# A change to a kernel

A Trainium2 kernel in raw Bass. Each change is traced through the code before it is run; then its result is given, and at the end why.

## The inputs

From the reference program:

~~~python
kernel_name = 'mk_adaln_ffn_d1_seqx_r4_5d9366'
~~~

The reference program's inputs, by name, type and shape:

~~~text
x: float32 [8, 256, 256]
cond_256: float32 [8, 64]
L0_cond_q_right: float32 [4, 64]
L0_cond_spectral_gate: float32 [1, 1, 1, 64]
L0_ffn_router_w: float32 [256, 8]
L0_ffn_router_b: float32 [8]
L0_ffn_w1: float32 [8, 256, 2048]
L0_ffn_b1: float32 [8, 2048]
L0_ffn_w2: float32 [8, 1024, 256]
L0_ffn_b2: float32 [8, 256]
~~~

## The kernel

This version passes the check below. Parts that the changes do not touch are left out, as marked.

~~~python
import concourse.bass as bass
from concourse import mybir
from contextlib import ExitStack
def adaln_moe_ffn_kernel(nc, x, cond, q_right, gate, router_w, router_b, w1, b1, w2, b2, out):
    F32 = mybir.dt.float32
    F32R = mybir.dt.float32r
    BF16 = mybir.dt.bfloat16
    F16 = mybir.dt.float16
    I32 = mybir.dt.int32
    ALU = mybir.AluOpType
    ACT = mybir.ActivationFunctionType
    AX = mybir.AxisListType
    P = 128
    BATCH, SEQ, DIM = x.shape
    TOK = BATCH * SEQ
    NB = TOK // P
    NE = router_w.shape[1]
    HID = w2.shape[1]
    QC = 4
    COLS = 32
    GROUPS = P // COLS
    QD = DIM // QC
    KH = DIM // P
    JH = QD // KH
    NC = HID // P
    ITEM = 512
    NSUB = ITEM // P
    SIZES = (256, 288, 320, 352, 384, 512)
    BLOCKS = [(size + P - 1) // P for size in SIZES]
    SPARE = TOK // ITEM - 1
    TAB = NE + SPARE
    UNIT = 1024
    W1U = KH * 2 * HID // UNIT
    W2U = HID // P * DIM // UNIT
    CPU1 = NC // W1U
    RING = 3
    CARRIED = NC + 1 - RING
    YB = 3
    BANK = (0, 1, 1, 0)
    PLACE = (0, 0, 1, 1)
    SIG_RING = 4
    BIG = 4096
    EPS = 1e-8
    x_flat = x.rearrange("b s d -> (b s) d")
    out_flat = out.rearrange("b s d -> (b s) d")
    x_rows = nc.dram_tensor("x_rows", (TOK, DIM), F32, kind="Internal").ap()
    ctx = ExitStack()
    with ctx:
        def sb(name, cols, dt=F32, rows=P):
            return ctx.enter_context(nc.sbuf_tensor(name, [rows, cols], dt))
        def ps(name):
            return ctx.enter_context(nc.psum_tensor(name, [P, 512], F32))
        def sem(name):
            return ctx.enter_context(nc.semaphore(name))
# ... lines 55 to 62 left out
        x_rot = x_tok
        sig = arena[:, 0:SIG_RING * ITEM].rearrange("p (c t) -> p c t", c=SIG_RING)
        u32 = arena[:, SIG_RING * ITEM:8 * ITEM].rearrange("p (c t) -> p c t", c=8 - SIG_RING)
        x_t = sb("x_t", NB * DIM)[:, :].rearrange("p (k t) -> p k t", k=KH)
# ... lines 67 to 71 left out
        work = sb("work", NB * P)
        logits_t = sb("logits_t", ITEM)
        y_out = [sb(f"y_out{b}", NSUB * DIM) for b in range(YB)]
        b1_t = sb("b1_t", P)
# ... lines 76 to 79 left out
        ident = sb("ident", P)
        iota = sb("iota", P)
        lower = sb("lower", P, BF16)
        ones16 = sb("ones16", P, BF16)
        ones = sb("ones", P)
# ... lines 85 to 88 left out
        spare_at = sb("spare_at", NE)
# ... lines 90 to 92 left out
        def early(rows, cols):
            taken[0] += cols
            return b2_all[0:rows, taken[0] - cols:taken[0]]
        q_rows = sb("q_rows", QD, rows=13)
        b1_rows = early(P, P)
# ... lines 98 to 110 left out
        iota16 = sb("iota16", P, BF16)
        wr = sb("wr", KH * NE)
        wr_rot = sb("wr_rot", KH * COLS)
        rb_rows = sb("rb_rows", 1)
        still = sb("still", ITEM, BF16)
        mx = sb("mx", NB)
        rank = sb("rank", NB, I32)
        in_row = sb("in_row", NE, BF16)
        e_steps = sb("e_steps", NB)
        oh = sb("oh", NB * NE, BF16)
        sm = sb("sm", 8 * NE)
        slot_q = sb("slot_q", NB, I32)
        slot_r = sb("slot_r", NB, I32)
        q16 = sb("q16", NB, BF16)
        r_f = sb("r_f", NB)
        idx_f = sb("idx_f", TAB * NSUB)
        def part(a, at, cols):
            return a[:, at:at + cols]
        TS = TAB * NSUB
        eq, cum, pos, ahead = (part(work, a * NB * NE, NB * NE) for a in range(4))
        slot_oh = part(work, 4 * NB * NE, NB * P // 2).bitcast(F16).rearrange("p (n r) -> p n r", n=NB)
        q_oh = sb("q_oh", NB * TS, F16)
        ct = sb("ct", NE * 8)
        pair = [[ps(f"{ag}{b}_ps") for ag in "ag"] for b in range(RING)]
        y_ps = [ps(f"y{h}_ps") for h in range(2)]
        xk_ps = pair[RING - 1]
        turn_ps = pair[0] + pair[1]
        early_ps, late_ps = y_ps
        consts_ready = sem("consts_ready")
        pool_chain = sem("pool_chain")
        dve_chain = sem("dve_chain")
        q_loaded = sem("q_loaded")
        wr_loaded = sem("wr_loaded")
        rb_loaded = sem("rb_loaded")
        b1_loaded = sem("b1_loaded")
# ... lines 146 to 158 left out
        b1_turned = sem("b1_turned")
        b1_t_done = sem("b1_t_done")
        x_turned = sem("x_turned")
        x_t_done = sem("x_t_done")
        x_t_done_v = sem("x_t_done_v")
        logits_t_ready = sem("logits_t_ready")
        logits_t_done = sem("logits_t_done")
        logits_ready = sem("logits_ready")
        in_row_ready = sem("in_row_ready")
        q_oh_ready = sem("q_oh_ready")
        ranks_ready = sem("ranks_ready")
        slots_ready = sem("slots_ready")
        idx_summed = sem("idx_summed")
        idx_ready = sem("idx_ready")
        s_idx_ready = sem("s_idx_ready")
        ctrl_ready = sem("ctrl_ready")
        rot_x_ready = sem("rot_x_ready")
        x_rot_done = sem("x_rot_done")
        x_rows_written = sem("x_rows_written")
# ... lines 178 to 181 left out
        gathered = [sem(f"gathered{s}") for s in range(NSUB)]
# ... lines 183 to 201 left out
        def f_size(w):
            return w & 7
        def f_expert(w):
            return (w >> 4) & (NE - 1)
        def load_last(eng):
            return eng.value_load(ctrl[0:1, 0:1], min_val=NE - 1, max_val=TAB - 1)
        def if_blocks(eng, word, body):
            with eng.If(f_size(word) < BLOCKS.index(3)):
                body(2)
            with eng.Else():
                with eng.If(f_size(word) < BLOCKS.index(4)):
                    body(3)
                with eng.Else():
                    body(4)
        def word_register(eng, name):
            return eng.alloc_register(name)
        def load_word(eng, register, i):
            eng.reg_load(register, ctrl[0:1, 1 + i:2 + i])
        def this_word(eng, register):
            return eng.snap(register, min_val=0, max_val=127)
        def spare_expert(eng, i):
            return f_expert(eng.value_load(ctrl[0:1, 1 + i:2 + i], min_val=0, max_val=127))
        def wrapped(c, i):
            return i + (2 if c >= CARRIED else 1)
        @block.sync
        def _(sp):
            sp.dma_start(q_rows[0:8, :], cond).then_inc(q_loaded, 16)
            sp.dma_start(q_rows[12:13, :], gate.rearrange("a b c j -> (a b c) j")).then_inc(q_loaded, 16)
            xv = x_flat.rearrange("(p n) d -> p n d", p=P)
            for g in range(4):
                sp.dma_start(x_tok[:, 4 * g:4 * g + 4, :], xv[:, 4 * g:4 * g + 4, :]).then_inc(x_loaded[g], 16)
            def load_w1(e, u):
                dst = w1_raw[:, u * UNIT:(u + 1) * UNIT].rearrange("p (b f) -> p b f", b=2 * KH)
                sp.dma_start(dst, w1_v[e, :, :, u * 256:(u + 1) * 256]).then_inc(w1_loaded[u], 16)
            def load_w2(e, h):
                dst = w2_raw[:, h * UNIT:(h + 1) * UNIT].rearrange("p (c d) -> p c d", d=DIM)
                sp.dma_start(dst, w2_v[e, h]).then_inc(w2_loaded[h], 16)
            def load_tile(i, e):
                for u in range(W1U):
                    sp.wait_ge(w1_split[u], i)
                    load_w1(e, u)
                for h in range(W2U):
                    sp.wait_ge(w2_split, i)
                    load_w2(e, h)
            for u in range(W1U):
                load_w1(0, u)
            for h in range(W2U):
                load_w2(0, h)
            for s in range(NSUB):
                sp.wait_ge(gathered[s], 16)
            sp.dma_start(b2_all[:, :], b2.rearrange("e d -> (e d)").partition_broadcast(P)).then_inc(b2_loaded, 16)
            for e in range(1, NE):
                load_tile(e, e)
            sp.wait_ge(ctrl_ready, 1)
            last_tile = load_last(sp)
            for i in range(NE, TAB):
                with sp.If(last_tile >= i):
                    load_tile(i, spare_expert(sp, i))
        @block.gpsimd
        def _(pool):
# ... lines 262 to 281 left out
            nc.gpsimd.iota(iota16[:, :], pattern=[[1, P]], base=0, channel_multiplier=0,
                           allow_small_or_imprecise_dtypes=True).then_inc(consts_ready, 1)
            nc.gpsimd.iota(tok_1[:, :], pattern=[[1, NB]], base=1, channel_multiplier=NB,
                           allow_small_or_imprecise_dtypes=True).then_inc(consts_ready, 1)
            nc.gpsimd.affine_select(out=lower[:, :], in_=ones16[:, :], compare_op=ALU.is_ge, fill=0.0,
                                    base=-1, pattern=[[1, P]], channel_multiplier=-1).then_inc(consts_ready, 1)
            nc.gpsimd.iota(spare_at[:, :], pattern=[[-ITEM, NE]], base=(NE - 1) * ITEM, channel_multiplier=0,
                           allow_small_or_imprecise_dtypes=True).then_inc(consts_ready, 1)
            for m, size in enumerate(SIZES[:-1]):
                last = nc.gpsimd.memset(sizes[:, m:m + 1], float(size))
            last.then_inc(consts_ready, 1)
            row_bound = pool.to_reg(TOK - 1)
            def gather(i):
                for s in range(NSUB):
                    nc.gpsimd.indirect_dma_start(
                        out=xg[:, s * DIM:(s + 1) * DIM], out_offset=None, in_=x_rows,
                        in_offset=bass.IndirectOffsetOnAxis(ap=g_idx[:, i * NSUB + s:i * NSUB + s + 1], axis=0),
                        bounds_check=row_bound, oob_is_err=False).then_inc(gathered[s], 16)
            def wait_gathered(i):
                for s in range(2, NSUB):
                    pool.wait_ge(gathered[s], (i + 1) * 16)
            def fetch(i):
                for s in range(NSUB):
                    nc.gpsimd.indirect_dma_start(
                        out=y_out[i % YB][:, s * DIM:(s + 1) * DIM], out_offset=None, in_=x_flat,
                        in_offset=bass.IndirectOffsetOnAxis(ap=g_idx[:, i * NSUB + s:i * NSUB + s + 1], axis=0),
                        bounds_check=row_bound, oob_is_err=False).then_inc(x_fetched[i % YB], 16)
            pool.wait_ge(x_rows_written, 4 * 16)
            pool.wait_ge(idx_ready, 1)
            def scatter_block(i, s):
                nc.gpsimd.indirect_dma_start(
                    out=out_flat,
                    out_offset=bass.IndirectOffsetOnAxis(ap=s_idx[:, i * NSUB + s:i * NSUB + s + 1], axis=0),
                    in_=y_out[i % YB][:, s * DIM:(s + 1) * DIM], in_offset=None,
                    bounds_check=row_bound, oob_is_err=False).then_inc(scattered[i % YB], 16)
            def scatter(i):
                for s in (0, 3, 1, 2):
                    if PLACE[s] == 0:
                        pool.wait_ge(y_done[BANK[s]], i + 2)
                    scatter_block(i, s)
            def wait_scattered(i):
                pool.wait_ge(scattered[i % YB], (i // YB + 1) * NSUB * 16)
# ... lines 324 to 345 left out
            def end_blocks(blocks):
                pool.wait_ge(last_added, 1)
                for s in range(1, min(blocks, 3)):
                    scatter_block(NE - 1, s)
                pool.wait_ge(last_added, 2)
                scatter_block(NE - 1, 0)
                if blocks == NSUB:
                    pool.wait_ge(last_added, 3)
                    scatter_block(NE - 1, 3)
                for i in range(NE - YB, NE - 1):
                    wait_scattered(i)
                pool.wait_ge(scattered[(NE - 1) % YB], ((NE - 1) // YB * NSUB + blocks) * 16)
# ... lines 358 to 369 left out
        @block.scalar
        def _(act):
            act.dma_start(q_rows[8:12, :], q_right).then_inc(q_loaded, 16)
            act.dma_start(wr[:, :], router_w.rearrange("(m k) e -> m (k e)", k=KH)).then_inc(wr_loaded, 16)
            act.wait_ge(pool_chain, 1)
            for g in range(GROUPS):
                act.dma_start(rb_rows[g * COLS:g * COLS + NE, :], router_b.rearrange("(e o) -> e o", o=1))\
                    .then_inc(rb_loaded, 16)
            act.dma_start(b1_rows[:, :], b1.rearrange("e (c f) -> (e c) f", f=P)).then_inc(b1_loaded, 16)
            for f in (0, 1, 2, 3, 4, 6):
                if f == 0:
                    act.wait_ge(sums_ready, 1)
                    nc.scalar.activation(nrm[:, 4:8], nrm[:, 0:4], ACT.Sqrt).then_inc(roots_ready, 1)
                act.wait_ge(x_turned, f + 1)
                nc.scalar.activation(x_t[:, f % 2, (f // 2) * 512:(f // 2 + 1) * 512], turn_ps[f % 4][:, :], ACT.Copy)\
                    .then_inc(x_t_done, 1)
            def w1_hi_part(i, u):
                act.wait_ge(w1_loaded[u], (i + 1) * 16)
                if i > 0:
                    act.wait_ge(a_done, (i - 1) * NC + CPU1 * (u + 1))
                nc.scalar.activation(w1_hi[:, u * UNIT:(u + 1) * UNIT], w1_raw[:, u * UNIT:(u + 1) * UNIT], ACT.Copy)\
                    .then_inc(w1_hi_done[u], 1)
            def w2_hi_part(i):
                for h in range(W2U):
                    act.wait_ge(w2_loaded[h], (i + 1) * 16)
                if i > 0:
                    act.wait_ge(mm2_done, i)
                nc.scalar.activation(w2_hi[:, :], w2_raw[:, :], ACT.Copy).then_inc(w2_hi_done, 1)
            w1_hi_part(0, 0)
            act.wait_ge(rb_loaded, GROUPS * 16)
            act.wait_ge(logits_t_ready, 1)
            nc.scalar.activation(logits_t[:, :], xk_ps[0][:, :], ACT.Identity, bias=rb_rows[:, 0:1])\
                .then_inc(logits_t_done, 1)
            x_rows_v = x_rows.rearrange("(p n) d -> p n d", p=P)
            for b in range(NB // 2):
                act.wait_ge(rot_x_ready, b + 1)
                nc.scalar.activation(x_rot[:, 2 * b:2 * b + 2, :], turn_ps[b % 4][:, :].rearrange("p (n d) -> p n d", n=2),
                                     ACT.Copy).then_inc(x_rot_done, 1)
                if b % 2 == 1:
                    act.wait_ge(x_rot_done, b + 1)
                    act.dma_start(x_rows_v[:, 2 * b - 2:2 * b + 2, :], x_rot[:, 2 * b - 2:2 * b + 2, :])\
                        .then_inc(x_rows_written, 16)
                if b == 0:
                    act.wait_ge(b1_turned, 1)
                    nc.scalar.activation(b1_t[:, :], early_ps[:, 0:P], ACT.Copy).then_inc(b1_t_done, 1)
                if b == 2:
                    w1_hi_part(0, 1)
            for u in range(2, W1U):
                w1_hi_part(0, u)
            act.sem_inc(sig_done[NC - 2], 1)
            act.sem_inc(sig_done[NC - 1], 1)
            nc.scalar.activation(table_warm[:, :], ones[:, 0:1], ACT.Sigmoid)
            w2_hi_part(0)
            def split_x(i, n):
                for k in range(KH):
                    act.wait_ge(xg_turned, i * KH + (k + 1))
                    nc.scalar.activation(xr_hi[:, k * ITEM:k * ITEM + n], xk_ps[k][:, 0:n], ACT.Copy)\
                        .then_inc(xr_hi_done[k], 1)
            def gates(i, e, c, n):
                act.wait_ge(g_done, i * NC + (c + 1))
                if c >= SIG_RING:
                    act.wait_ge(pair_free[c - SIG_RING], wrapped(c - SIG_RING, i))
                elif i > 0:
                    act.wait_ge(pair_free[c + SIG_RING], wrapped(c + SIG_RING, i - 1))
                else:
                    act.wait_ge(x_rows_written, 4 * 16)
                nc.scalar.activation(sig[:, c % SIG_RING, 0:n], pair[c % RING][1][:, 0:n], ACT.Sigmoid,
                                     bias=b1_t[:, bass.ds(e * (2 * NC) + (NC + c), 1)]).then_inc(sig_done[c], 1)
            def hi_u(i, c, n):
                act.wait_ge(pair_free[c], wrapped(c, i))
                nc.scalar.activation(u_hi[:, c * ITEM:c * ITEM + n], u32[:, c % (8 - SIG_RING), 0:n], ACT.Copy)\
                    .then_inc(u_hi_done, 1)
# ... lines 442 to 468 left out
        def _(dve):
            count = [0]
            def link(ins):
                count[0] += 1
                ins.then_inc(dve_chain, 1)
                dve.wait_ge(dve_chain, count[0])
            V = nc.vector
# ... lines 476 to 499 left out
            def signed(sgn, r0):
                for k in range(KH):
                    last = V.tensor_tensor(p4[:, k], sgn[:, :].rearrange("p (e m) -> p e m", m=QC),
                                           q3[:, k, r0:r0 + 4].unsqueeze(1).to_broadcast([P, 16, QC]), ALU.mult)
                return last
# ... lines 505 to 533 left out
            def spread(cf, mat, ready):
                c3 = cf[:, :].rearrange("p (k c) -> p k c", k=KH)
                link(V.tensor_tensor(c3, c3, nrm[:, 0:2].unsqueeze(2).to_broadcast([P, KH, QC]), ALU.mult))
                for k in range(KH):
                    V.tensor_tensor(mat[:, k * P:(k + 1) * P].rearrange("p (c j) -> p c j", c=QC),
                                    mask_j[:, :].unsqueeze(1).to_broadcast([P, QC, JH]),
                                    c3[:, k].unsqueeze(2).to_broadcast([P, QC, JH]), ALU.mult).then_inc(ready, 1)
            spread(coef_t, rot_t, rot_t_ready)
            spread(coef, rot, rot_ready)
            dve.wait_ge(wr_turned, 1)
            V.tensor_copy(wr_rot[:, :].rearrange("p (k e) -> p k e", k=KH)[:, :, 0:NE],
                          late_ps[:, 256:256 + KH * NE].rearrange("p (k e) -> p k e", k=KH)).then_inc(wr_ready, 1)
            for f in (5, 7):
                dve.wait_ge(x_turned, f + 1)
                V.tensor_copy(x_t[:, f % 2, (f // 2) * 512:(f // 2 + 1) * 512], turn_ps[f % 4][:, :])\
                    .then_inc(x_t_done_v, 1)
            dve.wait_ge(consts_ready, 8)
            V.tensor_scalar(rev[:, :], iota[:, 0:NE], -1.0, float(NE), ALU.mult, ALU.add)
            def w1_lo_part(i, u):
                dve.wait_ge(w1_hi_done[u], i + 1)
                V.tensor_tensor(w1_lo[:, u * UNIT:(u + 1) * UNIT], w1_raw[:, u * UNIT:(u + 1) * UNIT],
                                w1_hi[:, u * UNIT:(u + 1) * UNIT].bitcast(F32), ALU.subtract)\
                    .then_inc(w1_split[u], 1)
            def w2_lo_part(i):
                dve.wait_ge(w2_hi_done, i + 1)
                V.tensor_tensor(w2_lo[:, :], w2_raw[:, :],
                                w2_hi[:, :].bitcast(F32), ALU.subtract).then_inc(w2_split, 1)
            w1_lo_part(0, 0)
            en = "p (e n) -> p e n"
            ne = "p (e n) -> p n e"
            lg4 = late_ps[:, :].rearrange("p (j g z) -> p g j z", j=NB // GROUPS, g=GROUPS)[:, :, :, 0:NE]
            mx3 = mx[:, :].rearrange("p (g j) -> p g j", g=GROUPS)
            eq_en = eq[:, :].rearrange(en, n=NB)
            rev_en = rev[:, :].unsqueeze(2).to_broadcast([P, NE, NB])
            oh_en = oh[:, :].rearrange(en, n=NB)
            cum_en = cum[:, :].rearrange(en, n=NB)
            pos_en = pos[:, :].rearrange(en, n=NB)
            ahead_en = ahead[:, :].rearrange(en, n=NB)
            cnt, base, til, spare_end, spare_from, delta = (sm[:, a * NE:(a + 1) * NE] for a in range(6))
            dve.wait_ge(logits_ready, 1)
            link(V.tensor_reduce(mx3, lg4, AX.X, ALU.max))
            link(V.tensor_tensor(eq[:, :].rearrange("p (e g j) -> p g j e", e=NE, g=GROUPS), lg4,
                                 mx3.unsqueeze(3).to_broadcast([P, GROUPS, NB // GROUPS, NE]), ALU.is_ge))
            link(V.tensor_tensor(eq_en, eq_en, rev_en, ALU.mult))
            link(V.tensor_reduce(mx[:, :], eq[:, :].rearrange(ne, n=NB), AX.X, ALU.max))
            link(V.tensor_tensor(oh_en, rev_en, mx[:, :].unsqueeze(1).to_broadcast([P, NE, NB]), ALU.is_equal))
            with nc.allow_low_precision("counts up to 16"):
                V.tensor_reduce(in_row[:, :], oh_en, AX.X, ALU.add).then_inc(in_row_ready, 1)
            rows_before = xk_ps[1][:, 0:NE]
            totals = xk_ps[1][:, NE:2 * NE]
            link(V.tensor_tensor_scan(cum[:, :], ones[:, :], oh[:, :], 0.0, ALU.mult, ALU.add))
            V.tensor_scalar(e_steps[:, :], mx[:, :], -float(NSUB), float(NE * NSUB), ALU.mult, ALU.add)
            link(V.scalar_tensor_tensor(base, cum_en[:, :, NB - 1], 1.0, in_row[:, :], ALU.add, ALU.subtract))
            over = ct[:, 0:NE * SPARE].rearrange("p (e m) -> p e m", e=NE)
            dve.wait_ge(ranks_ready, 1)
            link(V.tensor_tensor(base, rows_before, base, ALU.subtract))
            V.tensor_copy(cnt, totals)
            V.scalar_tensor_tensor(over, totals.unsqueeze(2).to_broadcast([P, NE, SPARE]), 1.0 / ITEM,
                                   iota[:, 1:SPARE + 1].unsqueeze(1).to_broadcast([P, NE, SPARE]),
                                   ALU.mult, ALU.is_gt)
            link(V.tensor_tensor(pos_en, cum_en, base.unsqueeze(2).to_broadcast([P, NE, NB]), ALU.add))
            link(V.tensor_reduce(til, over, AX.X, ALU.add))
            link(V.tensor_tensor_scan(spare_end, ones[:, 0:NE], til, 0.0, ALU.mult, ALU.add))
            link(V.tensor_tensor(spare_from, spare_end, til, ALU.subtract))
            link(V.scalar_tensor_tensor(delta, spare_from, float(ITEM), spare_at[:, :], ALU.mult, ALU.add))
            link(V.scalar_tensor_tensor(ahead_en, pos_en, float(ITEM), delta.unsqueeze(2).to_broadcast([P, NE, NB]),
                                        ALU.is_ge, ALU.mult))
            link(V.tensor_tensor(pos[:, :], pos[:, :], ahead[:, :], ALU.add))
            link(V.tensor_tensor(pos[:, :], pos[:, :], oh[:, :], ALU.mult))
            with nc.allow_low_precision("whole numbers up to 2047"):
                link(V.tensor_reduce(rank[:, :], pos[:, :].rearrange(ne, n=NB), AX.X, ALU.add))
            V.tensor_single_scalar(slot_q[:, :], rank[:, :], 7, ALU.arith_shift_right)
            link(V.tensor_single_scalar(slot_r[:, :], rank[:, :], P - 1, ALU.bitwise_and))
            V.tensor_tensor(q16[:, :], slot_q[:, :], e_steps[:, :], ALU.add)
            link(V.tensor_copy(r_f[:, :], slot_r[:, :]))
            V.tensor_tensor(q_oh[:, :].rearrange("p (n q) -> p n q", n=NB),
                            iota16[:, 0:TS].unsqueeze(1).to_broadcast([P, NB, TS]),
                            q16[:, :].unsqueeze(2).to_broadcast([P, NB, TS]), ALU.is_equal).then_inc(q_oh_ready, 1)
            for n in range(NB):
                V.tensor_scalar(slot_oh[:, n, :], iota16[:, :], r_f[:, n:n + 1], tok_1[:, n:n + 1],
                                ALU.is_equal, ALU.mult).then_inc(slots_ready, 1)
            idx_ps = early_ps[:, 0:TS]
            dve.wait_ge(idx_summed, 1)
            V.tensor_scalar(g_idx[:, :], idx_ps, -1.0, 0.0, ALU.add, ALU.max).then_inc(idx_ready, 1)
            link(V.tensor_scalar(idx_f[:, 0:TS], idx_ps, 0.0, float(BIG), ALU.is_equal, ALU.mult))
            V.scalar_tensor_tensor(s_idx[:, :], idx_ps, -1.0, idx_f[:, 0:TS],
                                   ALU.add, ALU.add).then_inc(s_idx_ready, 1)
            MORE = len(SIZES) - 1
            steps = sm[:, 6 * NE:7 * NE]
            bigger = ct[:, 0:NE * MORE].rearrange("p (e m) -> p e m", m=MORE)
            link(V.tensor_tensor(bigger, cnt.unsqueeze(2).to_broadcast([P, NE, MORE]),
# ... lines 625 to 636 left out
            def split_x(i, n):
                for k in range(KH):
                    part_k = slice(k * ITEM, k * ITEM + n)
                    dve.wait_ge(xr_hi_done[k], i + 1)
                    V.tensor_tensor(xr_lo[:, part_k], xk_ps[k][:, 0:n], xr_hi[:, part_k].bitcast(F32), ALU.subtract)\
                        .then_inc(xr_lo_done[k], 1)
            def gated(i, e, c, n):
                dve.wait_ge(a_done, i * NC + (c + 1))
                dve.wait_ge(sig_done[c], wrapped(c, i))
                V.scalar_tensor_tensor(u32[:, c % (8 - SIG_RING), 0:n], pair[c % RING][0][:, 0:n], b1_t[:, bass.ds(e * (2 * NC) + c, 1)],
                                       sig[:, c % SIG_RING, 0:n], ALU.add, ALU.mult).then_inc(pair_free[c], 1)
            def lo_u(i, c, n):
                dve.wait_ge(u_hi_done, i * NC + (c + 1))
                at = c * ITEM
                V.tensor_tensor(u_lo[:, at:at + n], u32[:, c % (8 - SIG_RING), 0:n],
                                u_hi[:, at:at + n].bitcast(F32), ALU.subtract).then_inc(u_lo_done[c], 1)
            def add_b2(i, e, blocks):
                dve.wait_ge(x_fetched[i % YB], (i // YB + 1) * NSUB * 16)
                rows = y_out[i % YB][:, 0:blocks * DIM].rearrange("p (s d) -> p s d", s=blocks)
                V.tensor_tensor(rows, rows, b2_all[:, bass.ds(e * DIM, DIM)].unsqueeze(1).to_broadcast([P, blocks, DIM]),
                                ALU.add).then_inc(b2_added, 1)
            def bank_rows(i, h):
                rows = y_out[i % YB][:, :].rearrange("p (s d) -> p s d", s=NSUB)
                return rows[:, 1:3] if h else rows[:, 0:4:3]
            def add_rows(i):
                dve.wait_ge(mm2_done, i + 1)
                dve.wait_ge(b2_added, i + 1)
                for h in range(2):
                    half = bank_rows(i, h)
                    V.tensor_tensor(half, y_ps[h][:, :].rearrange("p (s d) -> p s d", s=2), half, ALU.add)\
                        .then_inc(y_done[h], 1)
# ... lines 668 to 708 left out
            dve.sem_inc(y_done[0], 1)
            dve.sem_inc(y_done[1], 1)
            dve.wait_ge(b1_t_done, 1)
            for s in range(2):
                dve.wait_ge(gathered[s], 16)
            w1_lo_part(0, 1)
            w1_lo_part(0, 2)
            dve.wait_ge(ctrl_ready, 1)
# ... lines 717 to 729 left out
        def _(pe):
            T = nc.tensor
            def keep_warm(out, times):
                for _ in range(times):
                    T.matmul(out[:, :], still[:, 0:P], still[:, :], start=True, stop=True)
# ... lines 735 to 743 left out
            for f in range(NB // 2):
# ... lines 745 to 747 left out
                for a in range(4):
                    xk = x_tok[:, 4 * (f // 2) + a, :].rearrange("p (m k) -> p k m", k=KH)
                    last = T.transpose(turn_ps[f % 4][:, a * P:(a + 1) * P], xk[:, f % 2], ident[:, :])
                last.then_inc(x_turned, 1)
                if f == 3:
                    pe.wait_ge(wr_loaded, 16)
                    pe.wait_ge(rot_t_ready, KH)
                    for k in range(KH):
                        last = T.matmul(late_ps[:, 256 + k * NE:256 + (k + 1) * NE], rot_t[:, k * P:(k + 1) * P],
                                        wr[:, k * NE:(k + 1) * NE], start=True, stop=True)
                    last.then_inc(wr_turned, 1)
            pe.wait_ge(b1_loaded, 16)
            T.transpose(early_ps[:, 0:P], b1_rows[:, :], ident[:, :]).then_inc(b1_turned, 1)
            pe.wait_ge(wr_ready, 1)
            pe.wait_ge(x_t_done, 6)
            pe.wait_ge(x_t_done_v, 2)
            for k in range(KH):
                for g in range(GROUPS):
                    last = T.matmul(xk_ps[0][g * COLS:(g + 1) * COLS, :], wr_rot[:, k * COLS:(k + 1) * COLS],
                                    x_t[:, k, g * 512:(g + 1) * 512], start=(k == 0), stop=(k == KH - 1))
            last.then_inc(logits_t_ready, 1)
            def rotate_blocks(b):
                if b >= 4:
                    pe.wait_ge(x_rot_done, b - 3)
                for n in (2 * b, 2 * b + 1):
                    for k in range(KH):
                        at = (n % 2) * DIM + k * P
                        last = T.matmul(turn_ps[b % 4][:, at:at + P], x_t[:, k, n * P:(n + 1) * P],
                                        rot[:, k * P:(k + 1) * P], start=True, stop=True)
                last.then_inc(rot_x_ready, 1)
            pe.wait_ge(rot_ready, KH)
            rotate_blocks(0)
            pe.wait_ge(logits_t_done, 1)
            for j in range(NB // GROUPS):
                last = T.transpose(late_ps[:, j * P:(j + 1) * P], logits_t[:, j * P:(j + 1) * P], ident[:, :])
            last.then_inc(logits_ready, 1)
            for b in range(1, 3):
                rotate_blocks(b)
            pe.wait_ge(consts_ready, 8)
            pe.wait_ge(in_row_ready, 1)
            T.matmul(xk_ps[1][:, 0:NE], lower[:, :], in_row[:, :], start=True, stop=True)
            T.matmul(xk_ps[1][:, NE:2 * NE], ones16[:, :], in_row[:, :], start=True, stop=True).then_inc(ranks_ready, 1)
            for b in range(3, NB // 2):
                rotate_blocks(b)
            pe.wait_ge(b1_t_done, 1)
            pe.wait_ge(q_oh_ready, 1)
            for n in range(NB):
                pe.wait_ge(slots_ready, n + 1)
                last = T.matmul(early_ps[:, 0:TS], slot_oh[:, n, :], q_oh[:, n * TS:(n + 1) * TS],
                                start=(n == 0), stop=(n == NB - 1))
            last.then_inc(idx_summed, 1)
            keep_warm(late_ps, 16)
            pe.wait_ge(ctrl_ready, 1)
# ... lines 801 to 803 left out
            def turn(subs, i16, end=True):
                for s in subs:
                    pe.wait_ge(gathered[s], i16)
                    for k in range(KH):
                        last = T.transpose(xk_ps[k][:, s * P:(s + 1) * P], xg[:, s * DIM + k * P:s * DIM + (k + 1) * P],
                                           ident[:, :])
                        if end and s == subs[-1]:
                            last.then_inc(xg_turned, 1)
            def turn_held(word, i16):
                with pe.If(f_size(word) >= BLOCKS.index(4)):
                    turn((3,), i16, end=False)
                with pe.If(f_size(word) >= BLOCKS.index(3)):
                    turn((2,), i16, end=False)
                turn((0, 1), i16)
# ... lines 818 to 828 left out
                        def w_part(w, k):
                            at = (c // CPU1) * UNIT + k * 512 + ag * 256 + (c % CPU1) * P
                            return w[:, at:at + P]
# ... lines 832 to 859 left out
            def second_product(word, at1):
                pe.wait_ge(w2_split, at1)
                for h in range(2):
                    pe.wait_ge(y_done[h], at1)
                with pe.If(f_size(word) >= BLOCKS.index(4)):
                    row_blocks((3,), at1)
                with pe.If(f_size(word) >= BLOCKS.index(3)):
                    row_blocks((2,), at1)
                row_blocks((1,), at1, done=outer_done)
                row_blocks((0,), at1, done=mm2_done)
            def by_size(word, low, high, body):
                if low == high:
                    body(low)
                    return
                middle = (low + high + 1) // 2
                with pe.If(f_size(word) < middle):
                    by_size(word, low, middle - 1, body)
                with pe.Else():
                    by_size(word, middle, high, body)
# ... lines 879 to 891 left out
_INS = ['x', 'cond_256', 'L0_cond_q_right', 'L0_cond_spectral_gate', 'L0_ffn_router_w', 'L0_ffn_router_b',
        'L0_ffn_w1', 'L0_ffn_b1', 'L0_ffn_w2', 'L0_ffn_b2']
_OUTS = [((8, 256, 256), 'float32')]
def kernel(**inputs):
# ... lines 896 to 901 left out
    for name in _INS:
        a = _np.ascontiguousarray(inputs[name])
        arrays[f"in_{name}_dram"] = a
        args.append(nc.dram_tensor(f"in_{name}_dram", a.shape, _mybir.dt.from_np(a.dtype), kind="ExternalInput").ap())
    for i, (shape, dtype) in enumerate(_OUTS):
        dt = _mybir.dt.from_np(_np.dtype(dtype))
        args.append(nc.dram_tensor(f"out_{i}_dram", shape, dt, kind="ExternalOutput").ap())
# ... lines 909 to 913 left out
~~~

## The check

Each version is built for the chip and then run in the instruction-level simulator with its race detector on. The run must end, and the outputs must be finite and agree with the reference within bounds. A version can fail by a data race, a semaphore race, a deadlock, NaN or inf, wrong values, a read of memory that it has not written, or a refusal by the build. The simulator fills memory that was never written with NaN and refuses most reads of bytes that still belong to an earlier tile.

## Change 1, to the kernel above

~~~diff
--- before.py
+++ after.py
@@ -36,6 +36,7 @@
     RING = 3
     CARRIED = NC + 1 - RING
     YB = 3
+    CONSTS = 9
     BANK = (0, 1, 1, 0)
     PLACE = (0, 0, 1, 1)
     SIG_RING = 4
@@ -116,18 +117,27 @@
         mx = sb("mx", NB)
         rank = sb("rank", NB, I32)
         in_row = sb("in_row", NE, BF16)
-        e_steps = sb("e_steps", NB)
+        e_from = sb("e_from", NB)
         oh = sb("oh", NB * NE, BF16)
         sm = sb("sm", 8 * NE)
         slot_q = sb("slot_q", NB, I32)
         slot_r = sb("slot_r", NB, I32)
-        q16 = sb("q16", NB, BF16)
+        q_f = sb("q_f", NB)
+        q_from = sb("q_from", NB)
+        past = sb("past", NB)
+        moved = sb("moved", NB)
+        over = sb("over", NE * SPARE)
+        sums = [sb(f"sums{b}", 4 + NE) for b in range(3)]
+        of_token = sb("of_token", NB * NE)
         r_f = sb("r_f", NB)
         idx_f = sb("idx_f", TAB * NSUB)
+        cnt, base, spare_from, delta = (sm[:, a * NE:(a + 1) * NE] for a in range(4))
+        til = sums[0][:, 4:4 + NE]
+        spare_end = sums[1][:, 4:4 + NE]
         def part(a, at, cols):
             return a[:, at:at + cols]
         TS = TAB * NSUB
-        eq, cum, pos, ahead = (part(work, a * NB * NE, NB * NE) for a in range(4))
+        eq, cum, pos = (part(work, a * NB * NE, NB * NE) for a in range(3))
         slot_oh = part(work, 4 * NB * NE, NB * P // 2).bitcast(F16).rearrange("p (n r) -> p n r", n=NB)
         q_oh = sb("q_oh", NB * TS, F16)
         ct = sb("ct", NE * 8)
@@ -167,6 +177,9 @@
         in_row_ready = sem("in_row_ready")
         q_oh_ready = sem("q_oh_ready")
         ranks_ready = sem("ranks_ready")
+        cnt_ready = sem("cnt_ready")
+        rank_ready = sem("rank_ready")
+        spare_ready = sem("spare_ready")
         slots_ready = sem("slots_ready")
         idx_summed = sem("idx_summed")
         idx_ready = sem("idx_ready")
@@ -226,10 +239,10 @@
         @block.sync
         def _(sp):
             sp.dma_start(q_rows[0:8, :], cond).then_inc(q_loaded, 16)
-            sp.dma_start(q_rows[12:13, :], gate.rearrange("a b c j -> (a b c) j")).then_inc(q_loaded, 16)
             xv = x_flat.rearrange("(p n) d -> p n d", p=P)
             for g in range(4):
                 sp.dma_start(x_tok[:, 4 * g:4 * g + 4, :], xv[:, 4 * g:4 * g + 4, :]).then_inc(x_loaded[g], 16)
+            sp.dma_start(b1_rows[:, :], b1.rearrange("e (c f) -> (e c) f", f=P)).then_inc(b1_loaded, 16)
             def load_w1(e, u):
                 dst = w1_raw[:, u * UNIT:(u + 1) * UNIT].rearrange("p (b f) -> p b f", b=2 * KH)
                 sp.dma_start(dst, w1_v[e, :, :, u * 256:(u + 1) * 256]).then_inc(w1_loaded[u], 16)
@@ -245,6 +258,11 @@
                     load_w2(e, h)
             for u in range(W1U):
                 load_w1(0, u)
+            x_rows_v = x_rows.rearrange("(p n) d -> p n d", p=P)
+            for b in range(1, NB // 2, 2):
+                sp.wait_ge(x_rot_done, b + 1)
+                sp.dma_start(x_rows_v[:, 2 * b - 2:2 * b + 2, :], x_rot[:, 2 * b - 2:2 * b + 2, :])\
+                    .then_inc(x_rows_written, 16)
             for h in range(W2U):
                 load_w2(0, h)
             for s in range(NSUB):
@@ -285,12 +303,47 @@
                            allow_small_or_imprecise_dtypes=True).then_inc(consts_ready, 1)
             nc.gpsimd.affine_select(out=lower[:, :], in_=ones16[:, :], compare_op=ALU.is_ge, fill=0.0,
                                     base=-1, pattern=[[1, P]], channel_multiplier=-1).then_inc(consts_ready, 1)
-            nc.gpsimd.iota(spare_at[:, :], pattern=[[-ITEM, NE]], base=(NE - 1) * ITEM, channel_multiplier=0,
+            nc.gpsimd.iota(spare_at[:, :], pattern=[[-NSUB, NE]], base=(NE - 1) * NSUB, channel_multiplier=0,
                            allow_small_or_imprecise_dtypes=True).then_inc(consts_ready, 1)
+            for a in range(3):
+                last = nc.gpsimd.memset(sums[a][:, :], 0.0)
+            last.then_inc(consts_ready, 1)
             for m, size in enumerate(SIZES[:-1]):
                 last = nc.gpsimd.memset(sizes[:, m:m + 1], float(size))
             last.then_inc(consts_ready, 1)
             row_bound = pool.to_reg(TOK - 1)
+            links = [5]
+            def link(ins):
+                links[0] += 1
+                ins.then_inc(pool_chain, 1)
+                pool.wait_ge(pool_chain, links[0])
+            G = nc.gpsimd
+            of_token_en = of_token[:, :].rearrange("p (e n) -> p e n", n=NB)
+            pool.wait_ge(consts_ready, CONSTS)
+            pool.wait_ge(cnt_ready, 1)
+            for m in range(SPARE):
+                last = G.tensor_single_scalar(over[:, m * NE:(m + 1) * NE], cnt, float((m + 1) * ITEM), ALU.is_gt)
+            link(last)
+            link(G.tensor_tensor(til, over[:, 0:NE], over[:, NE:2 * NE], ALU.add))
+            link(G.tensor_tensor(til, til, over[:, 2 * NE:3 * NE], ALU.add))
+            for step, (a, b) in zip((1, 2, 4), ((0, 1), (1, 2), (2, 1))):
+                link(G.tensor_tensor(sums[b][:, 4:4 + NE], sums[a][:, 4:4 + NE], sums[a][:, 4 - step:4 + NE - step], ALU.add))
+            pool.sem_inc(spare_ready, 1)
+            link(G.tensor_tensor(spare_from, spare_end, til, ALU.subtract))
+            link(G.tensor_single_scalar(spare_from, spare_from, float(NSUB), ALU.mult))
+            link(G.tensor_tensor(delta, spare_from, spare_at[:, :], ALU.add))
+            link(G.tensor_tensor(of_token_en, oh[:, :].rearrange("p (e n) -> p e n", n=NB),
+                                 delta.unsqueeze(2).to_broadcast([P, NE, NB]), ALU.mult))
+            for half in (4 * NB, 2 * NB):
+                link(G.tensor_tensor(of_token[:, 0:half], of_token[:, 0:half], of_token[:, half:2 * half], ALU.add))
+            link(G.tensor_tensor(moved[:, :], of_token[:, 0:NB], of_token[:, NB:2 * NB], ALU.add))
+            pool.wait_ge(rank_ready, 1)
+            link(G.tensor_single_scalar(past[:, :], q_f[:, :], float(NSUB), ALU.is_ge))
+            link(G.tensor_tensor(past[:, :], past[:, :], moved[:, :], ALU.mult))
+            link(G.tensor_tensor(past[:, :], past[:, :], e_from[:, :], ALU.add))
+            link(G.tensor_tensor(q_from[:, :], q_f[:, :], past[:, :], ALU.add))
+            for n in range(NB):
+                G.tensor_scalar(q_oh[:, n * TS:(n + 1) * TS], iota16[:, 0:TS], q_from[:, n:n + 1], None, ALU.is_equal)                    .then_inc(q_oh_ready, 1)
             def gather(i):
                 for s in range(NSUB):
                     nc.gpsimd.indirect_dma_start(
@@ -370,13 +423,13 @@
         @block.scalar
         def _(act):
             act.dma_start(q_rows[8:12, :], q_right).then_inc(q_loaded, 16)
+            act.dma_start(q_rows[12:13, :], gate.rearrange("a b c j -> (a b c) j")).then_inc(q_loaded, 16)
             act.dma_start(wr[:, :], router_w.rearrange("(m k) e -> m (k e)", k=KH)).then_inc(wr_loaded, 16)
             act.wait_ge(pool_chain, 1)
             for g in range(GROUPS):
                 act.dma_start(rb_rows[g * COLS:g * COLS + NE, :], router_b.rearrange("(e o) -> e o", o=1))\
                     .then_inc(rb_loaded, 16)
-            act.dma_start(b1_rows[:, :], b1.rearrange("e (c f) -> (e c) f", f=P)).then_inc(b1_loaded, 16)
-            for f in (0, 1, 2, 3, 4, 6):
+            for f in range(NB // 2 - 1):
                 if f == 0:
                     act.wait_ge(sums_ready, 1)
                     nc.scalar.activation(nrm[:, 4:8], nrm[:, 0:4], ACT.Sqrt).then_inc(roots_ready, 1)
@@ -395,26 +448,18 @@
                 if i > 0:
                     act.wait_ge(mm2_done, i)
                 nc.scalar.activation(w2_hi[:, :], w2_raw[:, :], ACT.Copy).then_inc(w2_hi_done, 1)
-            w1_hi_part(0, 0)
             act.wait_ge(rb_loaded, GROUPS * 16)
-            act.wait_ge(logits_t_ready, 1)
-            nc.scalar.activation(logits_t[:, :], xk_ps[0][:, :], ACT.Identity, bias=rb_rows[:, 0:1])\
-                .then_inc(logits_t_done, 1)
-            x_rows_v = x_rows.rearrange("(p n) d -> p n d", p=P)
+            for part, cols in enumerate((slice(0, 3 * P), slice(3 * P, 4 * P))):
+                act.wait_ge(logits_t_ready, part + 1)
+                nc.scalar.activation(logits_t[:, cols], xk_ps[part][:, cols], ACT.Identity, bias=rb_rows[:, 0:1])\
+                    .then_inc(logits_t_done, 1)
             for b in range(NB // 2):
                 act.wait_ge(rot_x_ready, b + 1)
                 nc.scalar.activation(x_rot[:, 2 * b:2 * b + 2, :], turn_ps[b % 4][:, :].rearrange("p (n d) -> p n d", n=2),
                                      ACT.Copy).then_inc(x_rot_done, 1)
-                if b % 2 == 1:
-                    act.wait_ge(x_rot_done, b + 1)
-                    act.dma_start(x_rows_v[:, 2 * b - 2:2 * b + 2, :], x_rot[:, 2 * b - 2:2 * b + 2, :])\
-                        .then_inc(x_rows_written, 16)
-                if b == 0:
-                    act.wait_ge(b1_turned, 1)
-                    nc.scalar.activation(b1_t[:, :], early_ps[:, 0:P], ACT.Copy).then_inc(b1_t_done, 1)
-                if b == 2:
-                    w1_hi_part(0, 1)
-            for u in range(2, W1U):
+            act.wait_ge(b1_turned, 1)
+            nc.scalar.activation(b1_t[:, :], early_ps[:, 0:P], ACT.Copy).then_inc(b1_t_done, 1)
+            for u in range(W1U):
                 w1_hi_part(0, u)
             act.sem_inc(sig_done[NC - 2], 1)
             act.sem_inc(sig_done[NC - 1], 1)
@@ -543,11 +588,9 @@
             dve.wait_ge(wr_turned, 1)
             V.tensor_copy(wr_rot[:, :].rearrange("p (k e) -> p k e", k=KH)[:, :, 0:NE],
                           late_ps[:, 256:256 + KH * NE].rearrange("p (k e) -> p k e", k=KH)).then_inc(wr_ready, 1)
-            for f in (5, 7):
-                dve.wait_ge(x_turned, f + 1)
-                V.tensor_copy(x_t[:, f % 2, (f // 2) * 512:(f // 2 + 1) * 512], turn_ps[f % 4][:, :])\
-                    .then_inc(x_t_done_v, 1)
-            dve.wait_ge(consts_ready, 8)
+            dve.wait_ge(x_turned, NB // 2)
+            V.tensor_copy(x_t[:, 1, 3 * 512:4 * 512], turn_ps[3][:, :]).then_inc(x_t_done_v, 1)
+            dve.wait_ge(consts_ready, CONSTS)
             V.tensor_scalar(rev[:, :], iota[:, 0:NE], -1.0, float(NE), ALU.mult, ALU.add)
             def w1_lo_part(i, u):
                 dve.wait_ge(w1_hi_done[u], i + 1)
@@ -558,22 +601,18 @@
                 dve.wait_ge(w2_hi_done, i + 1)
                 V.tensor_tensor(w2_lo[:, :], w2_raw[:, :],
                                 w2_hi[:, :].bitcast(F32), ALU.subtract).then_inc(w2_split, 1)
-            w1_lo_part(0, 0)
             en = "p (e n) -> p e n"
             ne = "p (e n) -> p n e"
-            lg4 = late_ps[:, :].rearrange("p (j g z) -> p g j z", j=NB // GROUPS, g=GROUPS)[:, :, :, 0:NE]
-            mx3 = mx[:, :].rearrange("p (g j) -> p g j", g=GROUPS)
+            lg = late_ps[:, :].rearrange("p (n z) -> p n z", n=NB)[:, :, 0:NE]
             eq_en = eq[:, :].rearrange(en, n=NB)
             rev_en = rev[:, :].unsqueeze(2).to_broadcast([P, NE, NB])
             oh_en = oh[:, :].rearrange(en, n=NB)
             cum_en = cum[:, :].rearrange(en, n=NB)
             pos_en = pos[:, :].rearrange(en, n=NB)
-            ahead_en = ahead[:, :].rearrange(en, n=NB)
-            cnt, base, til, spare_end, spare_from, delta = (sm[:, a * NE:(a + 1) * NE] for a in range(6))
             dve.wait_ge(logits_ready, 1)
-            link(V.tensor_reduce(mx3, lg4, AX.X, ALU.max))
-            link(V.tensor_tensor(eq[:, :].rearrange("p (e g j) -> p g j e", e=NE, g=GROUPS), lg4,
-                                 mx3.unsqueeze(3).to_broadcast([P, GROUPS, NB // GROUPS, NE]), ALU.is_ge))
+            link(V.tensor_reduce(mx[:, :], lg, AX.X, ALU.max))
+            link(V.tensor_tensor(eq[:, :].rearrange(ne, n=NB), lg, mx[:, :].unsqueeze(2).to_broadcast([P, NB, NE]),
+                                 ALU.is_ge))
             link(V.tensor_tensor(eq_en, eq_en, rev_en, ALU.mult))
             link(V.tensor_reduce(mx[:, :], eq[:, :].rearrange(ne, n=NB), AX.X, ALU.max))
             link(V.tensor_tensor(oh_en, rev_en, mx[:, :].unsqueeze(1).to_broadcast([P, NE, NB]), ALU.is_equal))
@@ -582,33 +621,19 @@
             rows_before = xk_ps[1][:, 0:NE]
             totals = xk_ps[1][:, NE:2 * NE]
             link(V.tensor_tensor_scan(cum[:, :], ones[:, :], oh[:, :], 0.0, ALU.mult, ALU.add))
-            V.tensor_scalar(e_steps[:, :], mx[:, :], -float(NSUB), float(NE * NSUB), ALU.mult, ALU.add)
+            V.tensor_scalar(e_from[:, :], mx[:, :], -float(NSUB), float(NE * NSUB), ALU.mult, ALU.add)
             link(V.scalar_tensor_tensor(base, cum_en[:, :, NB - 1], 1.0, in_row[:, :], ALU.add, ALU.subtract))
-            over = ct[:, 0:NE * SPARE].rearrange("p (e m) -> p e m", e=NE)
             dve.wait_ge(ranks_ready, 1)
+            V.tensor_copy(cnt, totals).then_inc(cnt_ready, 1)
             link(V.tensor_tensor(base, rows_before, base, ALU.subtract))
-            V.tensor_copy(cnt, totals)
-            V.scalar_tensor_tensor(over, totals.unsqueeze(2).to_broadcast([P, NE, SPARE]), 1.0 / ITEM,
-                                   iota[:, 1:SPARE + 1].unsqueeze(1).to_broadcast([P, NE, SPARE]),
-                                   ALU.mult, ALU.is_gt)
             link(V.tensor_tensor(pos_en, cum_en, base.unsqueeze(2).to_broadcast([P, NE, NB]), ALU.add))
-            link(V.tensor_reduce(til, over, AX.X, ALU.add))
-            link(V.tensor_tensor_scan(spare_end, ones[:, 0:NE], til, 0.0, ALU.mult, ALU.add))
-            link(V.tensor_tensor(spare_from, spare_end, til, ALU.subtract))
-            link(V.scalar_tensor_tensor(delta, spare_from, float(ITEM), spare_at[:, :], ALU.mult, ALU.add))
-            link(V.scalar_tensor_tensor(ahead_en, pos_en, float(ITEM), delta.unsqueeze(2).to_broadcast([P, NE, NB]),
-                                        ALU.is_ge, ALU.mult))
-            link(V.tensor_tensor(pos[:, :], pos[:, :], ahead[:, :], ALU.add))
             link(V.tensor_tensor(pos[:, :], pos[:, :], oh[:, :], ALU.mult))
             with nc.allow_low_precision("whole numbers up to 2047"):
                 link(V.tensor_reduce(rank[:, :], pos[:, :].rearrange(ne, n=NB), AX.X, ALU.add))
             V.tensor_single_scalar(slot_q[:, :], rank[:, :], 7, ALU.arith_shift_right)
             link(V.tensor_single_scalar(slot_r[:, :], rank[:, :], P - 1, ALU.bitwise_and))
-            V.tensor_tensor(q16[:, :], slot_q[:, :], e_steps[:, :], ALU.add)
+            V.tensor_copy(q_f[:, :], slot_q[:, :]).then_inc(rank_ready, 1)
             link(V.tensor_copy(r_f[:, :], slot_r[:, :]))
-            V.tensor_tensor(q_oh[:, :].rearrange("p (n q) -> p n q", n=NB),
-                            iota16[:, 0:TS].unsqueeze(1).to_broadcast([P, NB, TS]),
-                            q16[:, :].unsqueeze(2).to_broadcast([P, NB, TS]), ALU.is_equal).then_inc(q_oh_ready, 1)
             for n in range(NB):
                 V.tensor_scalar(slot_oh[:, n, :], iota16[:, :], r_f[:, n:n + 1], tok_1[:, n:n + 1],
                                 ALU.is_equal, ALU.mult).then_inc(slots_ready, 1)
@@ -618,6 +643,7 @@
             link(V.tensor_scalar(idx_f[:, 0:TS], idx_ps, 0.0, float(BIG), ALU.is_equal, ALU.mult))
             V.scalar_tensor_tensor(s_idx[:, :], idx_ps, -1.0, idx_f[:, 0:TS],
                                    ALU.add, ALU.add).then_inc(s_idx_ready, 1)
+            dve.wait_ge(spare_ready, 1)
             MORE = len(SIZES) - 1
             steps = sm[:, 6 * NE:7 * NE]
             bigger = ct[:, 0:NE * MORE].rearrange("p (e m) -> p e m", m=MORE)
@@ -709,8 +735,7 @@
             dve.sem_inc(y_done[0], 1)
             dve.sem_inc(y_done[1], 1)
             dve.wait_ge(b1_t_done, 1)
-            for s in range(2):
-                dve.wait_ge(gathered[s], 16)
+            w1_lo_part(0, 0)
             w1_lo_part(0, 1)
             w1_lo_part(0, 2)
             dve.wait_ge(ctrl_ready, 1)
@@ -749,23 +774,29 @@
                     xk = x_tok[:, 4 * (f // 2) + a, :].rearrange("p (m k) -> p k m", k=KH)
                     last = T.transpose(turn_ps[f % 4][:, a * P:(a + 1) * P], xk[:, f % 2], ident[:, :])
                 last.then_inc(x_turned, 1)
-                if f == 3:
+                if f == 5:
                     pe.wait_ge(wr_loaded, 16)
                     pe.wait_ge(rot_t_ready, KH)
                     for k in range(KH):
                         last = T.matmul(late_ps[:, 256 + k * NE:256 + (k + 1) * NE], rot_t[:, k * P:(k + 1) * P],
                                         wr[:, k * NE:(k + 1) * NE], start=True, stop=True)
                     last.then_inc(wr_turned, 1)
-            pe.wait_ge(b1_loaded, 16)
-            T.transpose(early_ps[:, 0:P], b1_rows[:, :], ident[:, :]).then_inc(b1_turned, 1)
+            def logits(g):
+                for k in range(KH):
+                    for a in range(GROUPS):
+                        last = T.matmul(xk_ps[g // 3][a * COLS:(a + 1) * COLS, g * P:(g + 1) * P],
+                                        wr_rot[:, k * COLS:(k + 1) * COLS],
+                                        x_t[:, k, (GROUPS * g + a) * P:(GROUPS * g + a + 1) * P],
+                                        start=(k == 0), stop=(k == KH - 1))
+                return last
             pe.wait_ge(wr_ready, 1)
             pe.wait_ge(x_t_done, 6)
-            pe.wait_ge(x_t_done_v, 2)
-            for k in range(KH):
-                for g in range(GROUPS):
-                    last = T.matmul(xk_ps[0][g * COLS:(g + 1) * COLS, :], wr_rot[:, k * COLS:(k + 1) * COLS],
-                                    x_t[:, k, g * 512:(g + 1) * 512], start=(k == 0), stop=(k == KH - 1))
+            for g in range(3):
+                last = logits(g)
             last.then_inc(logits_t_ready, 1)
+            pe.wait_ge(x_t_done, 7)
+            pe.wait_ge(x_t_done_v, 1)
+            logits(3).then_inc(logits_t_ready, 1)
             def rotate_blocks(b):
                 if b >= 4:
                     pe.wait_ge(x_rot_done, b - 3)
@@ -775,23 +806,26 @@
                         last = T.matmul(turn_ps[b % 4][:, at:at + P], x_t[:, k, n * P:(n + 1) * P],
                                         rot[:, k * P:(k + 1) * P], start=True, stop=True)
                 last.then_inc(rot_x_ready, 1)
+            pe.wait_ge(logits_t_done, 1)
+            for g in range(NB // GROUPS):
+                if g == 3:
+                    pe.wait_ge(logits_t_done, 2)
+                last = T.transpose(late_ps[:, g * P:(g + 1) * P], logits_t[:, g * P:(g + 1) * P], ident[:, :])
+            last.then_inc(logits_ready, 1)
             pe.wait_ge(rot_ready, KH)
-            rotate_blocks(0)
-            pe.wait_ge(logits_t_done, 1)
-            for j in range(NB // GROUPS):
-                last = T.transpose(late_ps[:, j * P:(j + 1) * P], logits_t[:, j * P:(j + 1) * P], ident[:, :])
-            last.then_inc(logits_ready, 1)
-            for b in range(1, 3):
+            for b in range(4):
                 rotate_blocks(b)
-            pe.wait_ge(consts_ready, 8)
+            pe.wait_ge(consts_ready, CONSTS)
             pe.wait_ge(in_row_ready, 1)
             T.matmul(xk_ps[1][:, 0:NE], lower[:, :], in_row[:, :], start=True, stop=True)
             T.matmul(xk_ps[1][:, NE:2 * NE], ones16[:, :], in_row[:, :], start=True, stop=True).then_inc(ranks_ready, 1)
-            for b in range(3, NB // 2):
+            for b in range(4, NB // 2):
                 rotate_blocks(b)
+            pe.wait_ge(b1_loaded, 16)
+            T.transpose(early_ps[:, 0:P], b1_rows[:, :], ident[:, :]).then_inc(b1_turned, 1)
             pe.wait_ge(b1_t_done, 1)
-            pe.wait_ge(q_oh_ready, 1)
             for n in range(NB):
+                pe.wait_ge(q_oh_ready, n + 1)
                 pe.wait_ge(slots_ready, n + 1)
                 last = T.matmul(early_ps[:, 0:TS], slot_oh[:, n, :], q_oh[:, n * TS:(n + 1) * TS],
                                 start=(n == 0), stop=(n == NB - 1))
~~~

### Trace

1. The hunks in order.
- `CONSTS = 9` is added.
- SBUF: `e_steps` becomes `e_from`. New are `q_f`, `q_from`, `past`, `moved`, `over`, `sums0..2` (4+NE columns) and `of_token`. `til` and `spare_end` move into `sums`; `ahead` goes.
- New semaphores: `cnt_ready`, `rank_ready`, `spare_ready`.
- SP: loses the `gate` load; gains the `b1_rows` load and the four `x_rows` writes.
- Pool: `spare_at` is now in units of NSUB; memsets of `sums`; a local `link` on `pool_chain` starting at 5; the spare-tile arithmetic; 16 writes of `q_oh`.
- ACT: gains the `gate` load; copies f = 0..6; `logits_t` in two parts; the `b1_t` copy and all `w1_hi_part(0, u)` come after the `x_rot` loop.
- DVE: copies f = 7 only; new `lg` layout; `cnt_ready` and `rank_ready`; waits on `spare_ready`; drops the `gathered` waits; `w1_lo_part(0, 0)` comes later.
- PE: `wr_turned` at f == 5; `logits(g)` into `xk_ps[g // 3]`; rotations regrouped; the b1 transpose comes later; a `q_oh_ready` wait per n.

2. Sizes. The output is (8, 256, 256), so TOK = 2048, NB = 16, DIM = 256, KH = 2, GROUPS = 4, NSUB = 4, SPARE = 3. `b1` is loaded as `(e c) f` onto 128 rows and the halving tree starts at `4 * NB`; both fit NE = 8, NC = 8. Then TAB = 11 and TS = 44. The SBUF growth is about 1 KiB per partition, and the total cannot be formed from the printed lines.

3. `consts_ready`. One increment is added, and the PE and DVE waits go from 8 to 9. Pool waits for 9 before `link`. If 8 was the full count, 9 is the new full count. Five increments were printed before; the others are in lines 262 to 281, left out. The `sums` zero columns are then written before the scan reads them.

4. `pool_chain`. `links = [5]` assumes five earlier increments, which sit in the same left-out lines and cannot be counted.

5. Does Pool read anything in PSUM? `cnt` is `sm`, copied by DVE from `totals` with `.then_inc(cnt_ready, 1)`. `oh`, `q_f`, `e_from` and `iota16` are all SBUF. No PSUM operand reaches Pool. `oh` was linked on DVE before the `cnt` copy, so `cnt_ready` covers it. `e_from` is followed by a `link` on the in-order DVE queue, well ahead of `rank_ready`.

6. The prefix sum. Step 1 writes sums1 = sums0 + sums0 shifted by 1 (columns 3..10). Step 2 writes sums2 from sums1 with columns 2..9. Step 4 writes sums1 from sums2 with columns 0..7. Columns 0..3 stay zero, so `spare_end = sums[1][:, 4:]` is the inclusive scan and `til` in sums0 is kept.

7. Slot values. Before, q = (pos + [pos ≥ 512]·(512·spare_from + 512·(7−e))) >> 7 + 4e. Now q_from = q + [q ≥ 4]·(4·spare_from + 4·(7−e)) + 4e. For e = 2, pos = 600, spare_from = 0: old (600 + 2560) >> 7 + 8 = 32; new 4 + 20 + 8 = 32. The low 7 bits are unchanged because the old shift was a multiple of 512. The tree folds 128 → 64 → 32 → 16 columns, which sums over e.

8. `spare_ready`: does the increment follow the write of `spare_end`? The line is `pool.sem_inc(spare_ready, 1)`, directly after the third `link` of the scan loop. That `link` ends in `pool.wait_ge(pool_chain, links[0])`, met only by the increment attached to the last scan instruction. The Trainium skill, "PSUM — Partial Sum Buffer", warns that an increment on a trailing sequencer instruction fires once earlier work is dispatched, not completed. Here a wait on the producer's own completion lies between the two. The order holds if that wait blocks the sequencer before the `sem_inc`, rather than riding on the next engine instruction; the Trainium skill does not say which. The DVE readers of `spare_end` are in lines 625 to 636, left out. This stays a possible race, not a shown one.

9. `x_t` copies and PE. ACT increments `x_t_done` for f = 0..6 in order. `logits(0..2)` read `x_t[:, k, 0:1536]`, which are f = 0..5, under `x_t_done ≥ 6`. `logits(3)` reads columns 1536..2047, f = 6 and 7, under `x_t_done ≥ 7` and `x_t_done_v ≥ 1`. The waits for reuse of `turn_ps[f % 4]` at f = 4..7 are in lines 745 to 747, left out. If they count `x_t_done` to f − 3, the counts 1..4 still mean f = 0..3, as in the old order. PE at f == 5 waits on `rot_t_ready`, which DVE gives before it waits on `wr_turned` or `x_turned`; no cycle forms.

10. Accumulation in `logits(g)`. For each g, k = 0 issues four `start=True` matmuls on quadrants a = 0..3, then k = 1 adds to each. The next g starts only after that. The Trainium skill, "PSUM — Partial Sum Buffer", states that a first matmul clears bits, not data, per bank and quadrant, so finished columns of g = 0 survive g = 1. Group 3 goes to `xk_ps[1]` columns 384..511, a different bank from the one ACT reads for part 0.

11. Layout. The transpose of block g puts quadrant a at `late_ps` column g·128 + a·32 + e. With `z` = 32 this is n = 4g + a, the `x_t` block index used in `logits`. The transposes overwrite columns 256..271 only after `wr_ready`. The rank matmuls write `xk_ps[1]` after PE passed `logits_t_done ≥ 2`.

12. Rotations. b = 0..3 write `turn_ps` after all eight copies were waited for. b = 4..7 wait on `x_rot_done ≥ b − 3`. SP waits for 2, 4, 6, 8 and writes blocks 0:4 to 12:16, giving `x_rows_written` = 64. `x_rot` aliases `x_tok`, whose transposes precede `rot_x_ready`.

13. Cycle check. SP reaches `load_w2` only after `x_rot_done` = 8, which needs PE past `in_row_ready`, which DVE gives with no w1 or w2 wait ahead of it. `b1_turned` follows rotation 7, and ACT waits for it after its last `x_rot` copy. PE waits on `q_oh_ready`; Pool needs `rank_ready`, which DVE gives before `idx_summed`. Pool reaches its gathers after the `q_oh` writes. The chain has no loop.

14. `b1_rows` lies in `b2_all`. The `b2_all` load waits on `gathered`, behind `idx_ready`, `idx_summed` and PE's wait on `b1_t_done`, so the transpose has read it. The index matmuls into `early_ps` follow the same wait.

15. Removed waits. DVE no longer waits on `gathered[0..1]` before `w1_lo_part`. Those operations touch `w1_raw`, `w1_hi` and `w1_lo` under `w1_hi_done[u]`, not `xg`. Whether these buffers alias anything is in lines 55 to 71, left out. ACT's first gate sigmoid keeps `x_rows_written ≥ 64`.

16. Pool opcodes. `is_gt`, `is_ge` and `is_equal` with a pointer scalar, bf16 input and F16 output run on SBUF only; the Trainium skill does not say whether Pool refuses any of these. The 16 `q_oh` writes are disjoint, and the in-place adds read and write matching elements, each behind a link.

17. Weighing. No fault is certain on the printed lines. Possible ones, by order met: a build refusal of a Pool opcode (step 16), a miscount of `pool_chain` (step 4), a race through `spare_ready` (step 8). The riskiest new access is DVE reading `spare_end`, closed by `dve.wait_ge(spare_ready, 1)` together with the `pool_chain` wait before the `sem_inc`. The forecast is a pass.

Verdict before the run: it passes the check (chance of passing: 57 in 100).

### Result

The version passed the check.

## Why change 1 passed

A near version failed with a data race:

~~~text
PsumBankConflict: PSUM bank conflict (core 0): Activation READ(a2_ps) and the earlier PE WRITE(a2_ps) both use PSUM bank 4, partitions 0-31, and nothing orders them: the earlier instruction is PE instruction #76 and engine Activation is only synchronized with PE instructions through #71.
Prior Instruction I-4864 :  PE Matmult out=[dt.float32@a2_ps_set+384:[[512, 32], [1, 128]]] in=[dt.float32@x_t_set+3584:[[4096, 128], [1, 128]], dt.float32@wr_rot_set+32:[[64, 128], [1, 32]]] start_tensor_calc=False stop_tensor_calc=True tile_size=(128, 32) tile_position=(0, 0) 
[cut]
~~~

From that version to this one:

~~~diff
--- before.py
+++ after.py
@@ -452,5 +452,5 @@
             for part, cols in enumerate((slice(0, 3 * P), slice(3 * P, 4 * P))):
                 act.wait_ge(logits_t_ready, part + 1)
-                nc.scalar.activation(logits_t[:, cols], xk_ps[0][:, cols], ACT.Identity, bias=rb_rows[:, 0:1])\
+                nc.scalar.activation(logits_t[:, cols], xk_ps[part][:, cols], ACT.Identity, bias=rb_rows[:, 0:1])\
                     .then_inc(logits_t_done, 1)
             for b in range(NB // 2):
@@ -785,5 +785,5 @@
                 for k in range(KH):
                     for a in range(GROUPS):
-                        last = T.matmul(xk_ps[0][a * COLS:(a + 1) * COLS, g * P:(g + 1) * P],
+                        last = T.matmul(xk_ps[g // 3][a * COLS:(a + 1) * COLS, g * P:(g + 1) * P],
                                         wr_rot[:, k * COLS:(k + 1) * COLS],
                                         x_t[:, k, (GROUPS * g + a) * P:(GROUPS * g + a + 1) * P],
~~~

The weakest place is the new two-part logits copy. ACT starts part 0 at `act.wait_ge(logits_t_ready, part + 1)`, met once `logits(0..2)` end, while PE goes on into `logits(3)`. Nothing orders those two.

The rule comes from the Trainium skill, "PSUM — Partial Sum Buffer": two engines may not touch one bank and quadrant at once, even at disjoint columns. The message agrees.

In the near version both lines named `xk_ps[0]`, which is `a2_ps`, bank 4 in the message. I-4864 writes `a2_ps_set+384` from `x_t_set+3584` (2048 + 1536) and `wr_rot_set+32` on partitions 0-31: g = 3, k = 1, a = 0. It is PE instruction #76, while ACT is synchronized only through #71, likely the last matmul of `logits(2)`. The ACT read is likely part 0, columns 0..383.

Here `xk_ps[g // 3]` sends group 3 to `xk_ps[1]`, another bank, and `xk_ps[part]` reads it there after the second increment. The rank matmuls into `xk_ps[1]` stand behind `pe.wait_ge(logits_t_done, 2)`.

The original kernel also kept all logits in `xk_ps[0]`. There a single `logits_t_ready` increment followed every logits matmul, so the read never overlapped a write. A chip run of this version: not run.

The trace in hindsight. Step 10 decided it: group 3 goes to `xk_ps[1]`, "a different bank from the one ACT reads for part 0"; step 11 closed the rank matmuls on that bank. Step 17 ranked the `spare_end` read as riskiest, whereas the near version broke at step 10's place.

The pass settles, for the build and simulator only, the Pool opcodes (step 16), the `consts_ready` and `pool_chain` counts (steps 3, 4) and the `sem_inc` on `spare_ready` (step 8); none of these faults showed. Steps 3, 4, 8, 9 and 15 rested on left-out lines, and step 2 inferred NE = 8 and NC = 8.

To carry over. When a PSUM evacuation is split so that ScalarE reads one part while TensorE still writes the next, check that the parts lie in different banks (or quadrants) or that a wait orders them; disjoint columns of one bank and quadrant are not enough.
